# # Move of the routed-expert residual add from GpSimd to VectorE in the last pipelined stage, with the waits on the gather semaphores moved to match

A Trainium2 kernel in raw Bass, reviewed for correctness before it was run.

## The reference

~~~python
import numpy as np
import jax
import jax.numpy as jnp
def _softmax(x, axis=-1):
    return jax.nn.softmax(x, axis=axis)
def _gelu(x):
    return jax.nn.gelu(x, approximate=True)
def _silu(x):
    return jax.nn.silu(x)
def _sigmoid(x):
    return jax.nn.sigmoid(x)
def _layernorm(x, axis=-1, eps=1e-05):
    m = jnp.mean(x, axis=axis, keepdims=True)
    v = jnp.var(x, axis=axis, keepdims=True)
    return (x - m) / jnp.sqrt(v + eps)
def _scatter_add(tgt, idx, src, axis=0):
    return tgt.at[idx].add(src)
def _segment_sum(src, seg, n):
    return jax.ops.segment_sum(src, seg, n)
kernel_name = 'mk_flamingo_gated_d2_seqx_r8_c8ef26'
def setup_inputs(seed: int=0):
    np.random.seed(seed)
    _w = jnp.asarray
    def _rec_inputs():
        import jax
        import jax.numpy as jnp
        _rk = jax.random.key(seed)
        x = -0.0002928 + 1 * jax.random.normal(jax.random.fold_in(_rk, 1), (64, 64, 128), jnp.float32)
        _lenS = 64 - jax.random.randint(jax.random.fold_in(_rk, 7), (64,), 0, max(1, 64 // 4) + 1, jnp.int32)
        _lenS2 = 64 - jax.random.randint(jax.random.fold_in(_rk, 8), (64,), 0, max(1, 64 // 4) + 1, jnp.int32)
        _ctx_2048P = jax.random.normal(jax.random.fold_in(_rk, 11), (64, 16, 256), jnp.float32)
        _ctx_2048c = jax.random.dirichlet(jax.random.fold_in(_rk, 511), 0.3 * jnp.ones((16,), jnp.float32), (64, 64))
        _ctx_2048t = jnp.einsum('bsk,bkd->bsd', _ctx_2048c, _ctx_2048P)
        _ctx_2048t = _ctx_2048t * jax.lax.rsqrt(jnp.mean(jnp.square(_ctx_2048t)) + 1e-12) * 0.953939
        ctx_2048 = -0.000514642 + 1.00011 * (_ctx_2048t + 0.3 * jax.random.normal(jax.random.fold_in(_rk, 611), (64, 64, 256), jnp.float32))
        _validS = jnp.arange(64)[None, :] < _lenS[:, None]
        _validS2 = jnp.arange(64)[None, :] < _lenS2[:, None]
        _causal = jnp.tril(jnp.ones((64, 64), dtype=bool))
        mask_BxS2_if0 = jnp.where(jnp.ones((64, 64), dtype=bool), 4, 0).astype(jnp.int32)
        _g = jax.random.normal(jax.random.fold_in(_rk, 9001), (2, 2), jnp.float32)
        _g = jnp.sign(_g) * jnp.maximum(jnp.abs(_g), 1.0) + (_g == 0) * 1.0
        g_xattn = _g[0]
        g_ffn = _g[1]
        return (x, ctx_2048, mask_BxS2_if0, g_xattn, g_ffn)
    x, ctx_2048, mask_BxS2_if0, g_xattn, g_ffn = _rec_inputs()
    def _L0_xattn_setup():
        import jax, jax.numpy as jnp
        import numpy as np
        NUM_HEADS = 16
        key = jax.random.key(seed)
        ks = jax.random.split(key, 5)
        dim = 128
        B, N, N_c = (4, 128, 32)
        x = jax.random.normal(ks[0], (B, N, dim), dtype=jnp.float32)
        context = jax.random.normal(ks[1], (B, N_c, 2 * dim), dtype=jnp.float32)
        w_qkv = jax.random.normal(ks[2], (3 * dim, dim), dtype=jnp.float32) * 0.02
        w_proj = jax.random.normal(ks[3], (dim, dim), dtype=jnp.float32) * 0.02
        b_proj = jax.random.normal(ks[4], (dim,), dtype=jnp.float32) * 0.02
        return {'x': x, 'context': context, 'w_qkv': w_qkv, 'w_proj': w_proj, 'b_proj': b_proj}
    _L0_xattn_all = _L0_xattn_setup()
    _L0_xattn_in = {k: v for k, v in _L0_xattn_all.items() if k in ('w_qkv', 'w_proj', 'b_proj')}
    del _L0_xattn_all
    def _L0_ffn_setup():
        import jax, jax.numpy as jnp
        import numpy as np
        H = 128
        I = 256
        E = 8
        B, S = (2, 128)
        def _swiglu(x, wg, wu, wd):
            return jax.nn.silu(x @ wg) * (x @ wu) @ wd
        key = jax.random.key(seed)
        ks = jax.random.split(key, 8)
        sc_h = 1.0 / np.sqrt(H)
        sc_i = 1.0 / np.sqrt(I)
        return {'hidden_states': jax.random.normal(ks[0], (B, S, H), jnp.float32), 'gate_w': jax.random.normal(ks[1], (H, E), jnp.float32) * sc_h, 'sh_gate': jax.random.normal(ks[2], (H, I), jnp.float32) * sc_h, 'sh_up': jax.random.normal(ks[3], (H, I), jnp.float32) * sc_h, 'sh_down': jax.random.normal(ks[4], (I, H), jnp.float32) * sc_i, 'rt_gate': jax.random.normal(ks[5], (E, H, I), jnp.float32) * sc_h, 'rt_up': jax.random.normal(ks[6], (E, H, I), jnp.float32) * sc_h, 'rt_down': jax.random.normal(ks[7], (E, I, H), jnp.float32) * sc_i}
    _L0_ffn_all = _L0_ffn_setup()
    _L0_ffn_in = {k: v for k, v in _L0_ffn_all.items() if k in ('gate_w', 'sh_gate', 'sh_up', 'sh_down', 'rt_gate', 'rt_up', 'rt_down')}
    del _L0_ffn_all
    def _L1_xattn_setup():
        import jax, jax.numpy as jnp
        import numpy as np
        B, L, P = (4, 512, 128)
        D_MODEL = 128
        D_GLOBAL = 256
        HEADDIM = 32
        EPSILON = 0.001
        RMS_EPS = 1e-05
        def rmsnorm(x, g, eps=RMS_EPS):
            var = jnp.mean(jnp.square(x), axis=-1, keepdims=True)
            return x * jax.lax.rsqrt(var + eps) * g
        def _hnet_depool(h, h_patch_full, patch_lens):
            h_patch = h_patch_full[..., :D_MODEL]
            bsz, plen = (h_patch.shape[0], h_patch.shape[1])
            seqlen = h.shape[1]
            logp = jnp.full((bsz, plen), -EPSILON, dtype=jnp.float32)
            bidx = jnp.cumsum(patch_lens, axis=1) - 1
            boundary_mask = jnp.zeros((bsz, seqlen), dtype=jnp.int32)
            boundary_mask = boundary_mask.at[jnp.arange(bsz)[:, None], bidx].set(1)
            dt = (-jnp.log(-jnp.expm1(logp))).astype(h_patch.dtype)
            x = h_patch / dt[..., None]
            n_heads = D_MODEL // HEADDIM
            A = -jnp.ones((n_heads,), dtype=jnp.float32)
            bcoef = jnp.exp(logp).astype(h_patch.dtype)
            x4 = x.reshape(bsz, plen, n_heads, HEADDIM)
            a = jnp.exp(dt[:, :, None] * A[None, None, :])
            u = (dt * bcoef)[:, :, None, None] * x4
            a_b = jnp.broadcast_to(a[..., None], u.shape)
            def comb(lft, rgt):
                aL, uL = lft
                aR, uR = rgt
                return (aL * aR, uL * aR + uR)
            _, s = jax.lax.associative_scan(comb, (a_b, u), axis=1)
            depool = s.reshape(bsz, plen, D_MODEL)
            plug = jnp.clip(jnp.cumsum(boundary_mask, axis=1) - 1, 0, plen - 1)
            depool_out = depool[jnp.arange(bsz)[:, None], plug]
            return depool_out + h
        key = jax.random.key(seed)
        k1, k2, k3, k4 = jax.random.split(key, 4)
        embeds = jax.random.normal(k1, (B, L, D_MODEL), dtype=jnp.float32)
        patch_embeds = jax.random.normal(k2, (B, P, D_GLOBAL), dtype=jnp.float32)
        patch_lens = jnp.full((B, P), L // P, dtype=jnp.int64)
        W_in = jax.random.normal(k3, (D_MODEL, D_MODEL), dtype=jnp.float32) * 0.02
        b_in = jnp.zeros((D_MODEL,), dtype=jnp.float32)
        g_res = jnp.ones((D_MODEL,), dtype=jnp.float32)
        g_init = jnp.ones((D_GLOBAL,), dtype=jnp.float32)
        return {'embeds': embeds, 'patch_embeds': patch_embeds, 'patch_lens': patch_lens, 'W_in': W_in, 'b_in': b_in, 'g_res': g_res, 'g_init': g_init}
    _L1_xattn_all = _L1_xattn_setup()
    _L1_xattn_in = {k: v for k, v in _L1_xattn_all.items() if k in ('W_in', 'b_in', 'g_res', 'g_init')}
    del _L1_xattn_all
    def _L1_ffn_setup():
        import jax, jax.numpy as jnp
        import numpy as np
        TOP_K = 2
        key = jax.random.key(seed)
        ks = jax.random.split(key, 5)
        B, S, H, E = (2, 128, 128, 8)
        return {'hidden_states': jax.random.normal(ks[0], (B, S, H), dtype=jnp.float32), 'router_w': jax.random.normal(ks[1], (E, H), dtype=jnp.float32) * 0.02, 'router_b': jax.random.normal(ks[2], (E,), dtype=jnp.float32) * 0.02, 'expert_w': jax.random.normal(ks[3], (E, H, H), dtype=jnp.float32) * 0.02, 'expert_b': jax.random.normal(ks[4], (E, H), dtype=jnp.float32) * 0.02}
    _L1_ffn_all = _L1_ffn_setup()
    _L1_ffn_in = {k: v for k, v in _L1_ffn_all.items() if k in ('router_w', 'router_b', 'expert_w', 'expert_b')}
    del _L1_ffn_all
    return {'x': x, 'ctx_2048': ctx_2048, 'mask_BxS2_if0': mask_BxS2_if0, 'g_xattn': g_xattn, 'g_ffn': g_ffn, 'L0_xattn_w_qkv': _L0_xattn_in['w_qkv'], 'L0_xattn_w_proj': _L0_xattn_in['w_proj'], 'L0_xattn_b_proj': _L0_xattn_in['b_proj'], 'L0_ffn_gate_w': _L0_ffn_in['gate_w'], 'L0_ffn_sh_gate': _L0_ffn_in['sh_gate'], 'L0_ffn_sh_up': _L0_ffn_in['sh_up'], 'L0_ffn_sh_down': _L0_ffn_in['sh_down'], 'L0_ffn_rt_gate': _L0_ffn_in['rt_gate'], 'L0_ffn_rt_up': _L0_ffn_in['rt_up'], 'L0_ffn_rt_down': _L0_ffn_in['rt_down'], 'L1_xattn_W_in': _L1_xattn_in['W_in'], 'L1_xattn_b_in': _L1_xattn_in['b_in'], 'L1_xattn_g_res': _L1_xattn_in['g_res'], 'L1_xattn_g_init': _L1_xattn_in['g_init'], 'L1_ffn_router_w': _L1_ffn_in['router_w'], 'L1_ffn_router_b': _L1_ffn_in['router_b'], 'L1_ffn_expert_w': _L1_ffn_in['expert_w'], 'L1_ffn_expert_b': _L1_ffn_in['expert_b']}
def reference(x, ctx_2048, mask_BxS2_if0, g_xattn, g_ffn, L0_xattn_w_qkv, L0_xattn_w_proj, L0_xattn_b_proj, L0_ffn_gate_w, L0_ffn_sh_gate, L0_ffn_sh_up, L0_ffn_sh_down, L0_ffn_rt_gate, L0_ffn_rt_up, L0_ffn_rt_down, L1_xattn_W_in, L1_xattn_b_in, L1_xattn_g_res, L1_xattn_g_init, L1_ffn_router_w, L1_ffn_router_b, L1_ffn_expert_w, L1_ffn_expert_b):
    import jax
    import jax.numpy as jnp
    def _L0_xattn_ref(x, context, w_qkv, w_proj, b_proj):
        import jax, jax.numpy as jnp
        import numpy as np
        NUM_HEADS = 16
        B, N, C = x.shape
        H = NUM_HEADS
        D = C // H
        scale = D ** (-0.5)
        qkv = (x @ w_qkv.T).reshape(B, N, 3, H, D).transpose(2, 0, 3, 1, 4)
        q, k, v = (qkv[0], qkv[1], qkv[2])
        N_c = context.shape[1]
        kv = context.reshape(B, N_c, 2, H, D).transpose(2, 0, 3, 1, 4)
        extra_k, extra_v = (kv[0], kv[1])
        k = jnp.concatenate([extra_k, k], axis=2)
        v = jnp.concatenate([extra_v, v], axis=2)
        dtype = q.dtype
        attn = jnp.einsum('bhnd,bhmd->bhnm', q * scale, k).astype(jnp.float32)
        attn = jax.nn.softmax(attn, axis=-1).astype(dtype)
        out = jnp.einsum('bhnm,bhmd->bhnd', attn, v)
        out = out.transpose(0, 2, 1, 3).reshape(B, N, C)
        return out @ w_proj.T + b_proj
    def _L0_ffn_ref(hidden_states, gate_w, sh_gate, sh_up, sh_down, rt_gate, rt_up, rt_down):
        import jax, jax.numpy as jnp
        import numpy as np
        H = 128
        I = 256
        E = 8
        B, S = (2, 128)
        def _swiglu(x, wg, wu, wd):
            return jax.nn.silu(x @ wg) * (x @ wu) @ wd
        b, s, h = hidden_states.shape
        x = hidden_states.reshape(-1, h)
        logits = x @ gate_w
        top_val = jnp.max(logits, axis=-1, keepdims=True)
        top_id = jnp.argmax(logits, axis=-1)
        score = jax.nn.sigmoid(top_val)
        xs = x * score
        g = jnp.einsum('th,ehi->eti', xs, rt_gate)
        u = jnp.einsum('th,ehi->eti', xs, rt_up)
        act = jax.nn.silu(g) * u
        y = jnp.einsum('eti,eih->eth', act, rt_down)
        onehot = jax.nn.one_hot(top_id, E, dtype=x.dtype)
        routed = jnp.einsum('eth,te->th', y, onehot)
        shared = _swiglu(x, sh_gate, sh_up, sh_down)
        return (shared + routed).reshape(b, s, h)
    def _L1_xattn_ref(embeds, patch_embeds, patch_lens, W_in, b_in, g_res, g_init):
        import jax, jax.numpy as jnp
        import numpy as np
        B, L, P = (4, 512, 128)
        D_MODEL = 128
        D_GLOBAL = 256
        HEADDIM = 32
        EPSILON = 0.001
        RMS_EPS = 1e-05
        def rmsnorm(x, g, eps=RMS_EPS):
            var = jnp.mean(jnp.square(x), axis=-1, keepdims=True)
            return x * jax.lax.rsqrt(var + eps) * g
        def _hnet_depool(h, h_patch_full, patch_lens):
            h_patch = h_patch_full[..., :D_MODEL]
            bsz, plen = (h_patch.shape[0], h_patch.shape[1])
            seqlen = h.shape[1]
            logp = jnp.full((bsz, plen), -EPSILON, dtype=jnp.float32)
            bidx = jnp.cumsum(patch_lens, axis=1) - 1
            boundary_mask = jnp.zeros((bsz, seqlen), dtype=jnp.int32)
            boundary_mask = boundary_mask.at[jnp.arange(bsz)[:, None], bidx].set(1)
            dt = (-jnp.log(-jnp.expm1(logp))).astype(h_patch.dtype)
            x = h_patch / dt[..., None]
            n_heads = D_MODEL // HEADDIM
            A = -jnp.ones((n_heads,), dtype=jnp.float32)
            bcoef = jnp.exp(logp).astype(h_patch.dtype)
            x4 = x.reshape(bsz, plen, n_heads, HEADDIM)
            a = jnp.exp(dt[:, :, None] * A[None, None, :])
            u = (dt * bcoef)[:, :, None, None] * x4
            a_b = jnp.broadcast_to(a[..., None], u.shape)
            def comb(lft, rgt):
                aL, uL = lft
                aR, uR = rgt
                return (aL * aR, uL * aR + uR)
            _, s = jax.lax.associative_scan(comb, (a_b, u), axis=1)
            depool = s.reshape(bsz, plen, D_MODEL)
            plug = jnp.clip(jnp.cumsum(boundary_mask, axis=1) - 1, 0, plen - 1)
            depool_out = depool[jnp.arange(bsz)[:, None], plug]
            return depool_out + h
        h = rmsnorm(embeds, g_res)
        h = jnp.einsum('bld,ed->ble', h, W_in) + b_in
        h_patch = rmsnorm(patch_embeds, g_init)
        return _hnet_depool(h, h_patch, patch_lens)
    def _L1_ffn_ref(hidden_states, router_w, router_b, expert_w, expert_b):
        import jax, jax.numpy as jnp
        import numpy as np
        TOP_K = 2
        logits = jnp.einsum('bsh,eh->bse', hidden_states, router_w) + router_b
        routing_weights = jax.nn.softmax(logits, axis=-1)
        _, top_k_indices = jax.lax.top_k(routing_weights, TOP_K)
        E = router_w.shape[0]
        mask = jax.nn.one_hot(top_k_indices, E, dtype=hidden_states.dtype).sum(axis=-2)
        out = jnp.einsum('bse,ehd,bsd->bsh', mask, expert_w, hidden_states)
        out = out + jnp.einsum('bse,eh->bsh', mask, expert_b)
        return out
    x = x + jnp.tanh(g_xattn[0]) * _L0_xattn_ref(_layernorm(x, axis=-1), ctx_2048, L0_xattn_w_qkv, L0_xattn_w_proj, L0_xattn_b_proj)
    x = x + jnp.tanh(g_ffn[0]) * _L0_ffn_ref(_layernorm(x, axis=-1), L0_ffn_gate_w, L0_ffn_sh_gate, L0_ffn_sh_up, L0_ffn_sh_down, L0_ffn_rt_gate, L0_ffn_rt_up, L0_ffn_rt_down)
    x = x + jnp.tanh(g_xattn[1]) * _L1_xattn_ref(_layernorm(x, axis=-1), ctx_2048, mask_BxS2_if0, L1_xattn_W_in, L1_xattn_b_in, L1_xattn_g_res, L1_xattn_g_init)
    x = x + jnp.tanh(g_ffn[1]) * _L1_ffn_ref(_layernorm(x, axis=-1), L1_ffn_router_w, L1_ffn_router_b, L1_ffn_expert_w, L1_ffn_expert_b)
    return x
_drawn_inputs = setup_inputs
def setup_inputs(seed=0):
    import zlib
    import numpy as np
    out = dict(_drawn_inputs(seed))
    spreads = {'g_ffn': (-1.0, 0.6),
     'L1_xattn_b_in': (0.0, 0.1),
     'L1_xattn_g_res': (1.0, 0.2),
     'L1_xattn_g_init': (1.0, 0.2)}
    factors = {'L0_xattn_w_qkv': 3.692, 'L1_ffn_expert_b': 3.806}
    for name, (base, spread) in spreads.items():
        noise = np.random.default_rng([zlib.crc32(name.encode()), seed]).standard_normal(out[name].shape)
        drawn = base * np.exp(spread * noise) if base else spread * noise
        out[name] = jnp.asarray(drawn.astype(out[name].dtype))
    for name, factor in factors.items():
        out[name] = (out[name] * factor).astype(out[name].dtype)
    return out
~~~

## The kernel before

This version passed the check below.

Parts that the change does not touch are left out, as marked.

~~~python
from contextlib import ExitStack
import numpy as np
import concourse.bass as bass
from concourse import mybir
F32 = mybir.dt.float32
F16 = mybir.dt.float16
BF16 = mybir.dt.bfloat16
I32 = mybir.dt.int32
U32 = mybir.dt.uint32
ALU = mybir.AluOpType
ACT = mybir.ActivationFunctionType
AX = mybir.AxisListType
ds = bass.ds
P = 128
CREDIT = 2
TURN = 4
EPS = 1e-5
class Tile:
    def __init__(self, n, turn=None, unroll=TURN):
        self.n, self.turn = n, turn
        self.t = n if turn is None else n + unroll * turn
        self.pair = n // 2 if turn is None else n // 2 + unroll // 2 * turn
        self.quad = n // 4 if turn is None else n // 4 + turn
        self.par, self.slot = n % 2, n % 4
    def cols(self, width):
        return ds(self.t * width, width)
    def done(self, per_tile=1, event=0):
# ... lines 28 to 63 left out
def flamingo_gated_two_layers(nc, x, ctx_k, ctx_v_swapped, consts, gates, w_qkv, w_proj, b_proj, gate_w,
                              sh_gate_up, sh_down, rt_gate_up, rt_down, patch_mask, w_in, b_in, g_res, g_init,
                              router_w, router_b, expert_w, expert_b, out):
    NT = x.shape[1] // P
    D = P
    H, HD = 16, 8
    HG, G = 4, 4
    SEQ = 64
    E = 8
    FF = 256
    PAIRS = P // SEQ
    NS = (NT * P + E * (P - 1)) // P
    NS += -NS % TURN
    CT = 4
    NC = NT // CT
    EARLY = NC // 2
    LAGS = 6
    REGION = NT * P + P
    SPARE = NS - NT
    AHEAD = 3
    with ExitStack() as ctx:
        def sb(name, shape, dt=F32):
            return ctx.enter_context(nc.sbuf_tensor(name, shape, dt))
        def sem(name):
            return ctx.enter_context(nc.semaphore(name))
        X = sb("X", [P, NT * D])
        CK = sb("CK", [P, NT * D])
        CV = sb("CV", [P, NT * D])
        VALL = sb("VALL", [P, NT * D])
        CW = [P, P, P, P, E, E, NS, 1, SEQ, TURN * E]
        CO = [sum(CW[:i]) for i in range(len(CW))]
# ... lines 95 to 128 left out
        XNT = sb("XNT", [P, NT * P])
# ... lines 130 to 166 left out
        YS = sb("YS", [P, 4, D])
# ... lines 168 to 208 left out
        DP = CV
# ... lines 210 to 216 left out
        ROWS = E * REGION + SPARE * P
        sorted_x = nc.dram_tensor("sorted_x", (ROWS, D), F32).ap()
        sorted_y = nc.dram_tensor("sorted_y", (NS * P, D), F32).ap()
        PS = ctx.enter_context(nc.psum_tensor("PS", [P, 8, 512], F32))
# ... lines 221 to 245 left out
        TILE_CHUNKS = [(0, 2), (2, 8), (8, NT)]
# ... lines 247 to 263 left out
        S = {n: sem("a_" + n) for n in names.split()}
# ... lines 265 to 287 left out
        scattered = sem("scattered")
        for n in "gated lifted acted down added".split():
            S["h_" + n] = sem("h_" + n)
        xs_in = [sem(f"xs_in{c}") for c in range(4)]
        wst_in = [sem(f"wst_in{c}") for c in range(4)]
        for n in "turned turned_kept lifted gated acted down kept".split():
            S["e_" + n] = sem("e_" + n)
        stored = [sem(f"stored{c}") for c in range(4)]
        y_in = [sem(f"y_in{c}") for c in range(4)]
        squared = sem("squared")
        sq_summed = sem("sq_summed")
        swap_in = sem("swap_in")
        crms_step = sem("crms_step")
        plug_step = sem("plug_step")
        for n in "hp_ready depooled dp_kept plugged picked placed put".split():
            S["c_" + n] = sem("c_" + n)
        for n in ("x2 stats moments vars roots means shifts hn_ready hnT_done hnT_kept added mixed x3 stats2 moments2 "
                  "normed xnT_done xnT_kept routed choice spread mask_turned mask_kept masked "
                  "summed out_ready").split():
            S["l_" + n] = sem("l_" + n)
        out_done = sem("out_done")
        block = ctx.enter_context(nc.Block())
        def arrived(eng, sems, tile):
            if tile is not None and tile.turn is None:
                for c, (lo, _) in enumerate(TILE_CHUNKS):
                    if tile.n == lo:
                        eng.wait_ge(sems[c], 16 if c < 2 else 48)
                        eng.nop(nofuse=True)
        def zero_tails(eng, half):
            eng.wait_ge(tails_known, 1)
# ... lines 318 to 320 left out
        def quad_credit(eng, *entries):
            for name, per_quad in entries:
                eng.sem_inc(S[name], per_quad)
        def credit(eng, *entries):
            for name, per_tile in entries:
                eng.sem_inc(S[name], CREDIT * per_tile)
        @block.sync
        def _(sp):
# ... lines 329 to 345 left out
            def turn_stack(s):
                sp.wait_ge(S["hi_ready"], s.done())
                sp.wait_ge(S["lo_ready"], s.done())
                sp.wait_ge(S["scored_t"], s.freed(4, 3, back=16))
                sp.nop(nofuse=True)
                sp.dma_start_transpose(qc[:, s.slot], stack[:, s.par, 0, 0:H, :].rearrange("p h c -> p (h c)"))\
                    .then_inc(stack_turned[s.par], 16)
# ... lines 353 to 358 left out
                    sp.dma_start(qc[24:P:32, a.slot, :, :], mT[:, a.par, :]).then_inc(shift_placed[a.par], 16)
            walk(sp, NT, LAGS, step)
            zero_tails(sp, 0)
            sp.wait_ge(rows_known, 1)
            sp.wait_ge(spare_zero, 16)
            sp.wait_ge(tails_zero, 16 * E)
            sp.wait_ge(scattered, 16 * NT)
            def load_rows(stage):
                l = stage(0)
                if l:
                    if not (l.turn is None and l.n < 4):
                        sp.wait_ge(S["e_turned"], l.freed(back=4))
                    row = sp.value_load(rows_of[0:1, ds(l.t, 1)], min_val=0, max_val=ROWS - P)
                    sp.dma_start(xs[:, l.slot, :], sorted_x[ds(row, P)]).then_inc(xs_in[l.slot], 16)
            walk(sp, NS, 2, load_rows)
            def store_out(stage):
                o = stage(12)
                if o:
                    sp.wait_ge(S["l_out_ready"], o.done())
                    sp.dma_start(out[:, o.cols(D)], X[:, o.cols(D)]).then_inc(out_done, 16)
            walk(sp, NT, 12, store_out, looped=False)
            sp.wait_ge(out_done, 16 * NT)
        @block.gpsimd
        def _(pool):
            credit(pool, ("rstd_ready", 1), ("var_eps", 1), ("bias_added", 1), ("v_spread", 1),
                   ("v_half", 1), ("r_copied", 1), ("r_var_eps", 1))
            quad_credit(pool, ("k_score", 2), ("k_summed", 3))
            credit(pool, *((n, 1) for n in "l_x2 l_vars l_roots l_means l_shifts l_added".split()))
            pool.memset(idle[:], 0.0).then_inc(idle_zero, 1)
            pool.memset(halfneg[:], -0.5)
            pool.memset(epsc[:], EPS)
            pool.memset(two_eps[:, 0:1], EPS * EPS / (1 + EPS))
            pool.memset(two_eps[:, 1:2], EPS)
            pool.memset(minus[:], -1.0)
            pool.memset(halves[:], -0.5)
            pool.memset(b1[:], 0.0)
            pool.memset(stack[:, 0], 0.0).then_inc(pool_consts, 1)
            pool.wait_ge(pool_consts, 1)
            pool.memset(stack[:, 0, 1:3, 0:H, 24:25], 1.0).then_inc(pool_consts, 1)
            late_loads = ((shd, sh_down), (rdn, rt_down), (w1, expert_w), (winT, w_in), (gres, g_res),
                          (rw1, router_w), (rb1, router_b), *((b1[32 * k:32 * k + E], expert_b) for k in range(3)),
                          *((ginit4[:, q * D:q * D + D], g_init) for q in range(CT)),
                          *((binB4[:, q * D:q * D + D], b_in) for q in range(CT)))
            def sum_onehots(e):
                pool.wait_ge(S["k_ranked"], e.quad_done())
                pool.tensor_tensor(pairs[:], onehot[:, 0:2, :], onehot[:, 2:4, :], ALU.add).then_inc(S["k_summed"], 1)
                pool.wait_ge(S["k_summed"], e.quad_done(3, 0))
                pool.tensor_tensor(four[:], pairs[:, 0:1, :], pairs[:, 1:2, :], ALU.add).then_inc(S["k_summed"], 1)
                pool.wait_ge(S["k_summed"], e.quad_done(3, 1))
                pool.tensor_tensor(before[:], before[:], four[:], ALU.add).then_inc(S["k_summed"], 1)
            def step(stage):
                l, f, a, m, k, e, o = (stage(i) for i in (0, 1, 4, 7, 13, 14, 16))
                if m:
                    pool.wait_ge(S["r_moments"], m.done())
                    pool.tensor_tensor(ve2[:, m.par:m.par + 1], mv2[:, m.par, 1:2], epsc[:], ALU.add)\
# ... lines 414 to 418 left out
                if a:
# ... lines 420 to 424 left out
                    for half in range(2):
# ... lines 426 to 430 left out
                        pool.tensor_copy(vp[rows, a.par, half, :, 0:HD],
                                         XN2[rows, a.t, 0:D].rearrange("p (h d) -> p h d", h=H))
                        pool.tensor_copy(vp[rows, a.par, 1 - half, :, 0:HD],
                                         CV[rows, a.cols(D)].rearrange("p (h d) -> p h d", h=H))\
                            .then_inc(S["v_spread" if half else "v_half"], 1)
                    pool.wait_ge(S["v_spread"], a.done())
# ... lines 437 to 443 left out
                if f:
                    pool.wait_ge(S["normed"], f.done())
                    if f.turn is None and f.n == 0:
                        pool.wait_ge(weights_ready, 3)
                    xt = X[:, f.cols(D)]
                    pool.tensor_tensor(xt, xt, bproj[:], ALU.add).then_inc(S["bias_added"], 1)
                if k and k.n == NT - TURN - 1:
                    sum_onehots(k)
                if k and k.slot == 3 and k.n < NT - 2 * TURN:
                    pool.wait_ge(S["k_faded"], k.quad_done())
                    rows = XN2[:, 4 * k.quad:4 * k.quad + 4, :]
                    pool.tensor_scalar(score[:], faded[:], 0.5, 0.5, ALU.mult, ALU.add).then_inc(S["k_score"], 1)
                    pool.wait_ge(S["r_normed"], k.done())
# ... lines 457 to 461 left out
                if o:
                    pool.wait_ge(S["k_placed"], o.quad_done(2, 1))
                    pool.wait_ge(S["k_score"], o.quad_done(2, 1))
                    pool.indirect_dma_start(out=sorted_x,
                                            out_offset=bass.IndirectOffsetOnAxis(ap=posu[:, o.t:o.t + 1], axis=0),
                                            in_=XN2[:, o.t, :], in_offset=None).then_inc(scattered, 16)
                if l and l.n == 1:
                    pool.memset(vp[:], 1.0)
# ... lines 470 to 481 left out
            def load_weights_and_store(stage):
                l, d = stage(0), stage(6)
                if l:
                    if l.slot == 0:
                        pool.reg_mov(four_experts, pool.value_load(texp[0:1, ds(l.quad, 1)], min_val=0, max_val=E ** 4 - 1))
                    four = pool.snap(four_experts, min_val=0, max_val=E ** 4 - 1)
                    pool.reg_mov(expert_of, four // E ** l.slot % E)
                    expert = pool.snap(expert_of, min_val=0, max_val=E - 1)
                    if not (l.turn is None and l.n < 4):
                        pool.wait_ge(S["e_lifted"], l.freed(back=4))
                    pool.dma_start(wst[:, l.slot, :], rt_gate_up[:, ds(expert * (2 * FF), 2 * FF)]).then_inc(wst_in[l.slot], 16)
                if d:
                    pool.wait_ge(S["e_kept"], d.done())
                    pool.dma_start(sorted_y[ds(d.t * P, P)], YS[:, d.slot, :]).then_inc(stored[d.slot], 16)
            def crms_power(part):
                columns = part.stop - part.start
                pool.wait_ge(crms_step, 2)
                pool.tensor_tensor(crms[:, part], crms[:, part], halfneg[:].to_broadcast([P, columns]), ALU.pow)\
                    .then_inc(crms_step, 1)
            def context_scales(k):
                if k == 0:
                    pool.wait_ge(sq_summed, 2 * NC + 2)
                    for q in range(PAIRS):
                        pool.dma_start(ssv[SEQ * q:SEQ * q + SEQ, 1, :], ssv[SEQ * (1 - q):SEQ * (2 - q), 0, :])\
                            .then_inc(swap_in, 16)
                elif k == 3:
                    pool.wait_ge(swap_in, 32)
                    pool.tensor_tensor(crms[:], ssk[:], ssv[:, 1, :], ALU.add).then_inc(crms_step, 1)
                    pool.wait_ge(crms_step, 1)
                    pool.tensor_scalar(crms[:], crms[:], 0.5 / D, EPS, ALU.mult, ALU.add).then_inc(crms_step, 1)
                elif k == 4:
                    crms_power(slice(0, 2 * CT))
                elif k == 5:
                    crms_power(slice(2 * CT, 4 * CT))
            walk(pool, NS, 6, load_weights_and_store, drain=context_scales)
            def gather(t):
                pool.indirect_dma_start(out=XN2[:, t, 0:D], out_offset=None, in_=sorted_y,
                                        in_offset=bass.IndirectOffsetOnAxis(ap=places[:, t:t + 1], axis=0))\
                    .then_inc(y_in[t % 4], 16)
            pool.wait_ge(places_known, 1)
            for done in stored:
                pool.wait_ge(done, 16 * (NS // 4))
            for t in range(AHEAD):
                gather(t)
            def last_step(stage):
                x, v, f, a = (stage(i) for i in (0, 2, 4, 6))
                if x:
                    if x.t + AHEAD < NT:
                        gather(x.t + AHEAD)
                    if x.slot == 0:
                        pool.wait_ge(S["h_added"], Tile(x.quad).done())
                    pool.wait_ge(y_in[x.slot], 16 * (x.quad + 1))
                    pool.tensor_tensor(X[:, x.cols(D)], X[:, x.cols(D)], XN2[:, x.t, 0:D], ALU.add)\
                        .then_inc(S["l_x2"], 1)
                if v or a:
                    turn = v.done() if v else a.done() + 4
                    both = slice(0 if v else 1, 2 if a else 1)
                    par = (v or a).par
                    if v:
                        pool.wait_ge(S["l_moments"], v.done())
                        pool.wait_ge(S["l_hn_ready"], v.freed())
                    if a:
                        pool.wait_ge(S["l_moments2"], a.done())
                        pool.wait_ge(S["l_normed"], a.freed())
                    pool.tensor_tensor(vv[:, par, both], mm[:, par, both, 1], two_eps[:, both], ALU.add)\
                        .then_inc(S["l_vars"], 1)
                    pool.tensor_tensor(nm[:, par, both], mm[:, par, both, 0], minus[:, both], ALU.mult)\
                        .then_inc(S["l_means"], 1)
                    pool.wait_ge(S["l_vars"], turn)
                    pool.tensor_tensor(roots[:, par, both], vv[:, par, both], halves[:, both], ALU.pow)\
                        .then_inc(S["l_roots"], 1)
                    pool.wait_ge(S["l_means"], turn)
                    pool.wait_ge(S["l_roots"], turn)
                    pool.tensor_tensor(shifts[:, par, both], nm[:, par, both], roots[:, par, both], ALU.mult)\
                        .then_inc(S["l_shifts"], 1)
                if f:
                    pool.wait_ge(S["l_hn_ready"], f.done())
                    if f.slot == 0:
                        pool.wait_ge(S["c_put"], Tile(f.quad).done())
                    pool.tensor_tensor(X[:, f.cols(D)], X[:, f.cols(D)], DP[:, f.cols(D)], ALU.add)\
                        .then_inc(S["l_added"], 1)
                if x and x.t == 2:
                    crms_power(slice(4 * CT, NT))
            walk_flat(NT, 12, last_step)
        @block.scalar
        def _(act):
            credit(act, ("xnT_kept", 1), ("exped", 4), ("on_kept", 1), ("hi_ready", 1), ("v_kept", 1),
                   ("max_kept", 1), ("o_kept", 1), ("ctx_hi", 1), ("q_kept", 1), ("ctx_kept", 1),
                   ("r_xnT_kept", 1))
            quad_credit(act, ("k_faded", 1))
            credit(act, ("h_gated", 2), ("e_turned_kept", 1), ("e_gated", 1), ("c_hp_ready", 1),
                   ("l_hn_ready", 1), ("l_hnT_kept", 1), ("l_normed", 1), ("l_xnT_kept", 1), ("l_mask_kept", 1))
            act.wait_ge(gate_in, 16)
            nc.scalar.activation(tgate[:], gate[:], ACT.Tanh).then_inc(gates_ready, 1)
            def ctx_hi(f):
                arrived(act, ck_in, f)
                act.wait_ge(S["ctx_turned"], f.freed())
                nc.scalar.copy(parts(f.par, 2, 8, 0, 16).rearrange("p h (c d) -> p h c d", c=2),
                               twice_over(CK[:, f.cols(D)].rearrange("p (h d) -> p h d", h=H)))\
                    .then_inc(S["ctx_hi"], 1)
            def exp_chunk(b, j):
# ... lines 583 to 585 left out
            def step(stage):
# ... lines 587 to 622 left out
                if f:
# ... lines 624 to 629 left out
                    last.then_inc(S["hi_ready"], 1)
                    nc.scalar.copy(XN2[:, ds(f.t, 1), 0:D], PS[:, 4, 3 * P:4 * P].unsqueeze(1)).then_inc(S["v_kept"], 1)
                if l:
                    if l.turn is None and l.n == 0:
# ... lines 634 to 637 left out
                if c:
                    act.wait_ge(S["r_xnT_done"], c.done())
                    nc.scalar.copy(XNT[:, c.cols(P)], PS[:, 6, 2 * P:3 * P]).then_inc(S["r_xnT_kept"], 1)
                if b:
                    act.wait_ge(S["o_turned"], b.freed())
# ... lines 643 to 715 left out
            def last_step(stage):
                l, f, n, b, m = (stage(i) for i in (3, 4, 7, 8, 10))
                if l:
                    act.wait_ge(S["l_hnT_done"], l.freed())
                    act.wait_ge(S["l_shifts"], l.done())
                    nc.scalar.activation(hn[:, l.par, :], X[:, l.cols(D)], ACT.Identity,
                                         bias=shifts[:, l.par, 0:1], scale=roots[:, l.par, 0:1]).then_inc(S["l_hn_ready"], 1)
                if n:
                    act.wait_ge(S["l_xnT_done"], n.freed())
                    act.wait_ge(S["l_shifts"], n.done() + 4)
                    nc.scalar.activation(xn[:, n.par, :], X[:, n.cols(D)], ACT.Identity, bias=shifts[:, n.par, 1:2],
                                         scale=roots[:, n.par, 1:2]).then_inc(S["l_normed"], 1)
                if f:
                    act.wait_ge(S["l_mixed"], f.freed())
                    act.wait_ge(S["l_hnT_done"], f.done())
                    nc.scalar.copy(hnT[:, f.par, :], PS[:, 0, 0:P]).then_inc(S["l_hnT_kept"], 1)
                if b:
                    if not (b.turn is None and b.n < 2):
                        act.wait_ge(S["l_masked"], b.freed(back=4))
                    act.wait_ge(S["l_xnT_done"], b.done())
                    nc.scalar.copy(xnT4[:, b.slot, :], PS[:, 2, 0:P]).then_inc(S["l_xnT_kept"], 1)
                if m:
                    act.wait_ge(S["l_summed"], m.freed())
                    act.wait_ge(S["l_mask_turned"], m.done())
                    nc.scalar.copy(mask1T[:, m.par, :], bank16(0)[0:3 * 32, 512:512 + P]).then_inc(S["l_mask_kept"], 1)
            walk(act, NT, 12, last_step, early=filling, looped=False)
        @block.vector
        def _(dve):
            credit(dve, ("stats", 1), ("moments", 1), ("normed", 1), ("lo_ready", 1), ("ctx_stacked", 1),
                   ("k_kept", 1), ("maxed", 4), ("recip_ready", 1),
                   ("o_normed", 1), ("x_updated", 1), ("r_stats", 1), ("r_moments", 1), ("r_normed", 1))
            quad_credit(dve, ("k_choice", 5), ("k_placed", 2))
            credit(dve, ("h_acted", 2), ("h_added", 1), ("e_acted", 1), ("e_kept", 1),
                   *((n, 1) for n in ("c_dp_kept c_picked c_put l_stats l_moments l_x3 l_stats2 l_moments2 "
                                      "l_masked l_out_ready").split()), ("l_choice", 4))
            dve.sem_inc(sq_summed, 2)
            dve.memset(stack[:, 1], 0.0).then_inc(odd_stack, 1)
            dve.wait_ge(odd_stack, 1)
            dve.memset(stack[:, 1, 1:3, 0:H, 24:25], 1.0).then_inc(odd_stack, 1)
            def first_weights():
                dve.wait_ge(qkv_in, 16)
                dve.tensor_scalar(wqkv[:, 0:D], wqkv[:, 0:D], float(HD) ** -0.5, None, ALU.mult).then_inc(qkv_ready, 1)
                dve.wait_ge(consts_in, 16)
                dve.tensor_copy(ident16[:], identf).then_inc(weights_ready, 1)
            def other_weights():
                dve.wait_ge(weights_in, 48)
                dve.wait_ge(gates_ready, 1)
                dve.tensor_scalar(bproj[:], bproj[:], tgate[:, 0:1], None, ALU.mult).then_inc(weights_ready, 1)
                dve.tensor_scalar(wproj[:], wproj[:], tgate[:, 0:1], None, ALU.mult).then_inc(weights_ready, 1)
            def sequence_ends():
                dve.wait_ge(mask_in, 16)
                dve.memset(onesf[:], 1.0).then_inc(ends_step, 1)
                dve.tensor_copy(pm[:, 0, :], pm_i[:]).then_inc(ends_step, 1)
                dve.wait_ge(ends_step, 2)
                dve.tensor_tensor_scan(pm[:, 1, :], onesf[0:SEQ, 0:SEQ], pm[:, 0, :], -1.0, ALU.mult, ALU.add)\
                    .then_inc(ends_step, 1)
                dve.wait_ge(ends_step, 3)
                dve.tensor_scalar(pm[:, 2, :], pm[:, 1, :], 0.0, float(SEQ), ALU.is_lt, ALU.mult).then_inc(ends_step, 1)
                dve.wait_ge(ends_step, 4)
                dve.tensor_tensor(ends16[:, 0, :], pm[:, 1, :], pm[:, 2, :], ALU.add).then_inc(ends_step, 1)
                dve.tensor_copy(ends16[:, 1, :], place_no[0:SEQ]).then_inc(ends_step, 1)
            no8 = exp_no8.unsqueeze(1).to_broadcast([P, TURN, E])
# ... lines 778 to 801 left out
            def place(k):
                dve.wait_ge(S["k_ranked"], k.quad_done())
                dve.tensor_tensor(mine[:], ranks, onehot[:], ALU.mult).then_inc(S["k_placed"], 1)
                dve.wait_ge(S["k_placed"], k.quad_done(2, 0))
                dve.tensor_reduce(posu[:, ds(k.quad * TURN, TURN)], mine[:], AX.X, ALU.max).then_inc(S["k_placed"], 1)
                if k.turn is None and k.n >= NT - 2 * TURN:
                    dve.wait_ge(S["k_faded"], k.quad_done())
                    rows = XN2[:, 4 * k.quad:4 * k.quad + 4, :]
                    dve.tensor_scalar(score[:], faded[:], 0.5, 0.5, ALU.mult, ALU.add).then_inc(S["k_score"], 1)
                    dve.wait_ge(S["r_normed"], k.done())
# ... lines 812 to 818 left out
            def step(stage):
# ... lines 820 to 823 left out
                if l:
                    arrived(dve, x_in, l)
                    dve.bn_stats(st[:, l.par, :], X[:, l.cols(D)]).then_inc(S["stats"], 1)
                if m:
                    dve.wait_ge(S["bias_added"], m.done())
                    dve.wait_ge(S["projected"], m.done())
                    dve.tensor_tensor(X[:, m.cols(D)], PS[:, 6, P:2 * P], X[:, m.cols(D)], ALU.add)\
                        .then_inc(S["x_updated"], 1)
                if g and g.slot == 3:
# ... lines 833 to 837 left out
                if m:
                    dve.wait_ge(S["x_updated"], m.done())
                    dve.nop(nofuse=True)
                    dve.bn_stats(str_[:, m.par, :], X[:, m.cols(D)]).then_inc(S["r_stats"], 1)
                if l:
                    dve.wait_ge(S["stats"], l.done())
                    dve.nop(nofuse=True)
                    dve.bn_aggr(mv[:, l.par, :], st[:, l.par, :]).then_inc(S["moments"], 1)
                if l and l.turn is None and l.n == 0:
                    first_weights()
# ... lines 848 to 897 left out
            def shared_add(c):
                dve.wait_ge(S["h_down"], Tile(c).done())
                xc = X[:, c * CT * D:(c + 1) * CT * D]
                dve.tensor_tensor(xc, PS[:, down_bank(c), :], xc, ALU.add).then_inc(S["h_added"], 1)
            def products_in_drain(k):
                if k == 0:
# ... lines 904 to 1018 left out
            def sorted_step(stage):
                l, s, d = stage(0), stage(3), stage(5)
                if d:
                    dve.wait_ge(S["e_down"], d.done())
                    if not (d.turn is None and d.n < 4):
                        dve.wait_ge(stored[d.slot], 16 * d.quad)
                    dve.tensor_copy(YS[:, d.slot, :], PS[:, 6 + d.par, 0:D]).then_inc(S["e_kept"], 1)
                if s:
# ... lines 1027 to 1056 left out
                        patch_no[rows], None, ALU.is_equal)
                last.then_inc(S["c_picked"], 1)
            def depooled(c):
                f = Tile(c)
                if c == 0:
                    dve.wait_ge(late_ready, 6)
                dve.wait_ge(S["c_placed"], f.freed())
                dve.wait_ge(S["c_depooled"], f.done())
                dve.tensor_tensor(dp[:, f.par, :], PS[:, 7, :], ginit4[:], ALU.mult).then_inc(S["c_dp_kept"], 1)
            def put_down(c):
                dve.wait_ge(S["c_placed"], Tile(c).done())
                dve.tensor_tensor(DP[:, c * CT * D:(c + 1) * CT * D], PS[:, 3, :], binB4[:], ALU.add)\
                    .then_inc(S["c_put"], 1)
            def filling(s):
                if s == 0:
                    dve.wait_ge(S["e_down"], Tile(NS - 1).done())
                if 1 <= s <= NC:
                    shared_product(EARLY + (s - 1) // 2, (s - 1) % 2)
                    put_down(s - 1)
                if s < NC:
                    depooled(s)
                    pick_plugs(s)
                if s % 2 == 0 and 2 <= s <= NC:
                    shared_add(EARLY + s // 2 - 1)
            def last_step(stage):
                w, a, r, m, o = (stage(i) for i in (1, 6, 9, 10, 12))
                if w:
                    dve.wait_ge(S["l_x2"], w.done())
                    dve.bn_stats(st[:, w.par, :], X[:, w.cols(D)]).then_inc(S["l_stats"], 1)
                if a:
                    dve.wait_ge(S["l_added"], a.done())
                    dve.wait_ge(S["l_mixed"], a.done())
                    dve.tensor_tensor(X[:, a.cols(D)], PS[:, 1, 0:D], X[:, a.cols(D)], ALU.add).then_inc(S["l_x3"], 1)
                if w:
                    dve.wait_ge(S["l_shifts"], w.freed())
                    dve.wait_ge(S["l_stats"], w.done())
                    dve.nop(nofuse=True)
                    dve.bn_aggr(mm[:, w.par, 0, :], st[:, w.par, :]).then_inc(S["l_moments"], 1)
                if a:
                    dve.wait_ge(S["l_x3"], a.done())
                    dve.nop(nofuse=True)
                    dve.bn_stats(str_[:, a.par, :], X[:, a.cols(D)]).then_inc(S["l_stats2"], 1)
                if r:
                    dve.wait_ge(S["l_routed"], r.done())
                    dve.nop(nofuse=True)
                    dve.max(mx8[:, r.par, :], PS[:, 3, 0:E]).then_inc(S["l_choice"], 1)
                if a:
                    dve.wait_ge(S["l_shifts"], a.freed() + 4)
                    dve.wait_ge(S["l_stats2"], a.done())
                    dve.nop(nofuse=True)
                    dve.bn_aggr(mm[:, a.par, 1, :], str_[:, a.par, :]).then_inc(S["l_moments2"], 1)
                if r:
                    dve.wait_ge(S["l_choice"], r.done(4, 0))
                    dve.nop(nofuse=True)
                    dve.max_index(ix8[:, r.par, :], mx8[:, r.par, :], PS[:, 3, 0:E]).then_inc(S["l_choice"], 1)
                if m:
                    dve.wait_ge(S["l_spread"], m.done())
                    dve.wait_ge(S["l_summed"], m.freed())
                    dve.tensor_tensor(z[:, m.par], PS[:, 4:6, :].rearrange("p b (e t) -> p (b e) t", t=P),
                                      xnT4[:, m.slot, :].unsqueeze(1).to_broadcast([P, E, P]), ALU.mult)\
                        .then_inc(S["l_masked"], 1)
                if r:
                    both = [P, 2, E]
                    dve.wait_ge(S["l_choice"], r.done(4, 1))
                    dve.tensor_tensor(picked[:, r.par], exp_no.unsqueeze(1).to_broadcast(both),
                                      ix8[:, r.par, 0:2].unsqueeze(2).to_broadcast(both), ALU.is_equal)\
                        .then_inc(S["l_choice"], 1)
                if o:
                    dve.wait_ge(S["l_summed"], o.done())
                    dve.tensor_tensor(X[:, o.cols(D)], PS[:, 6 + o.par, 0:D], X[:, o.cols(D)], ALU.add)\
                        .then_inc(S["l_out_ready"], 1)
                if r:
                    dve.wait_ge(S["l_mask_turned"], r.freed())
                    dve.wait_ge(S["l_spread"], r.freed())
                    dve.wait_ge(S["l_choice"], r.done(4, 2))
                    copies = [P, 3 * 32 // E, E]
                    dve.tensor_tensor(mask1[:, r.par, :].rearrange("p (c e) -> p c e", e=E),
                                      picked[:, r.par, 0:1, :].to_broadcast(copies),
                                      picked[:, r.par, 1:2, :].to_broadcast(copies), ALU.add).then_inc(S["l_choice"], 1)
            walk(dve, NT, 12, last_step, lead=filling, looped=False)
        @block.tensor
        def _(pe):
            credit(pe, ("xnT_done", 1), ("qkv_done", 1), ("qk_turned", 1), ("ctx_turned", 1), ("scored", 4),
                   ("max_turned", 1), ("scored_t", 4), ("averaged", 4), ("o_turned", 1), ("on_turned", 1),
                   ("projected", 1), ("r_xnT_done", 1), ("r_routed", 1))
            quad_credit(pe, ("k_ranked", 1))
            credit(pe, *((n, 1) for n in ("h_down e_turned e_lifted e_down c_plugged c_depooled c_placed l_hnT_done "
                                          "l_mixed l_xnT_done l_routed l_spread l_mask_turned l_summed").split()),
                   ("h_lifted", 2))
            def keep_busy(times, bank):
# ... lines 1147 to 1214 left out
            def shared_down(c):
# ... lines 1216 to 1221 left out
                pe.wait_ge(S["h_acted"], Tile(c).done(2, 1))
                pe.wait_ge(S["h_added"], Tile(c).freed(back=2 if c < EARLY else 1))
                for q in range(CT):
                    for i in range(2):
# ... lines 1226 to 1257 left out
            def step(stage):
# ... lines 1259 to 1373 left out
                if rt:
                    if past in (6, 7, 8):
                        keep_busy(4, 4)
                    pe.wait_ge(S["r_normed"], rt.done())
                    nc.tensor.transpose(PS[:, 6, 2 * P:3 * P], XN2[:, rt.t, 0:D], identf).then_inc(S["r_xnT_done"], 1)
                if b:
                    average(b, 2)
# ... lines 1381 to 1386 left out
            def sorted_step(stage):
# ... lines 1388 to 1390 left out
                if f:
                    pe.wait_ge(S["e_turned_kept"], f.freed())
                    pe.wait_ge(xs_in[f.slot], 16 * (f.quad + 1))
                    nc.tensor.transpose(PS[:, f.par, 0:P], xs[:, f.slot, 0:D], identf).then_inc(S["e_turned"], 1)
                if s:
                    pe.wait_ge(S["e_acted"], s.freed())
                    pe.wait_ge(wst_in[s.slot], 16 * (s.quad + 1))
                    pe.wait_ge(S["e_turned_kept"], s.done())
                    for i in range(4):
# ... lines 1400 to 1444 left out
            def filling(s):
                if s == 0:
                    pe.wait_ge(S["h_added"], Tile(EARLY - 1).done())
                    shared_lift(EARLY, 0)
                if 1 <= s <= NC:
# ... lines 1450 to 1457 left out
                if s == NC + 1:
                    pe.wait_ge(S["c_put"], Tile(NC - 1).done())
                    pe.wait_ge(S["h_added"], Tile(NC - 1).done())
            pe.wait_ge(bias_ready, 20)
            pe.wait_ge(late_ready, 8)
            def last_step(stage):
                f, s, b, r, m, y = (stage(i) for i in (4, 5, 8, 9, 10, 11))
                if r:
                    pe.wait_ge(S["l_choice"], r.freed(4, 1, back=4))
                    pe.wait_ge(S["l_xnT_kept"], r.done())
                    nc.tensor.matmul(PS[:, 3, 0:E], xnT4[:, r.slot, :], rw1[:, 0:E], start=True, stop=False)
                    nc.tensor.matmul(PS[:, 3, 0:E], ones16[:], rbs[:], start=False, stop=True)\
                        .then_inc(S["l_routed"], 1)
                if m:
                    pe.wait_ge(S["l_masked"], m.freed(back=1))
                    pe.wait_ge(S["l_choice"], m.done(4, 3))
                    for e in range(E):
                        last = nc.tensor.matmul(PS[:, 4 + e // 4, e % 4 * P:e % 4 * P + P],
# ... lines 1476 to 1493 left out
                if y:
                    pe.wait_ge(S["l_out_ready"], y.freed())
                    pe.wait_ge(S["l_masked"], y.done())
                    for e in range(E):
                        nc.tensor.matmul(PS[:, 6 + y.par, 0:D], z[:, y.par, e, :], w1[:, e * D:e * D + D],
# ... lines 1499 to 1508 left out
def constants(ns):
# ... lines 1510 to 1517 left out
    region[0] = np.tile(np.arange(8) * 33 * P, 4)
# ... lines 1519 to 1521 left out
def kernel(**inputs):
# ... lines 1523 to 1559 left out
    args = [nc.dram_tensor(k, v.shape, _mybir.dt.from_np(v.dtype), kind="ExternalInput").ap() for k, v in arrays.items()]
    args.append(nc.dram_tensor("out_dram", (128, nt * 128), _mybir.dt.float32, kind="ExternalOutput").ap())
# ... lines 1562 to 1565 left out
~~~

## The change

The add that folds the gathered expert output `XN2` into the residual `X` leaves the GpSimd stream and runs on VectorE, which needs the result next for its layer-norm statistics. GpSimd keeps issuing the indirect gathers. Each gather now first waits for the previous gather on the same `y_in` semaphore, a wait the old add supplied implicitly. VectorE waits on `h_added` and `y_in` itself, and the independent `l_x3` add sits between the new add and `bn_stats` to cover its latency. One cross-engine hop per tile goes away, and GpSimd has less elementwise work.

~~~diff
--- before.py
+++ after.py
@@ -382,9 +382,9 @@
         def _(pool):
             credit(pool, ("rstd_ready", 1), ("var_eps", 1), ("bias_added", 1), ("v_spread", 1),
                    ("v_half", 1), ("r_copied", 1), ("r_var_eps", 1))
             quad_credit(pool, ("k_score", 2), ("k_summed", 3))
-            credit(pool, *((n, 1) for n in "l_x2 l_vars l_roots l_means l_shifts l_added".split()))
+            credit(pool, *((n, 1) for n in "l_vars l_roots l_means l_shifts l_added".split()))
             pool.memset(idle[:], 0.0).then_inc(idle_zero, 1)
             pool.memset(halfneg[:], -0.5)
             pool.memset(epsc[:], EPS)
             pool.memset(two_eps[:, 0:1], EPS * EPS / (1 + EPS))
@@ -514,8 +514,10 @@
                 elif k == 5:
                     crms_power(slice(2 * CT, 4 * CT))
             walk(pool, NS, 6, load_weights_and_store, drain=context_scales)
             def gather(t):
+                if t >= 4:
+                    pool.wait_ge(y_in[t % 4], 16 * (t // 4))
                 pool.indirect_dma_start(out=XN2[:, t, 0:D], out_offset=None, in_=sorted_y,
                                         in_offset=bass.IndirectOffsetOnAxis(ap=places[:, t:t + 1], axis=0))\
                     .then_inc(y_in[t % 4], 16)
             pool.wait_ge(places_known, 1)
@@ -527,13 +529,8 @@
                 x, v, f, a = (stage(i) for i in (0, 2, 4, 6))
                 if x:
                     if x.t + AHEAD < NT:
                         gather(x.t + AHEAD)
-                    if x.slot == 0:
-                        pool.wait_ge(S["h_added"], Tile(x.quad).done())
-                    pool.wait_ge(y_in[x.slot], 16 * (x.quad + 1))
-                    pool.tensor_tensor(X[:, x.cols(D)], X[:, x.cols(D)], XN2[:, x.t, 0:D], ALU.add)\
-                        .then_inc(S["l_x2"], 1)
                 if v or a:
                     turn = v.done() if v else a.done() + 4
                     both = slice(0 if v else 1, 2 if a else 1)
                     par = (v or a).par
@@ -746,9 +743,9 @@
                    ("o_normed", 1), ("x_updated", 1), ("r_stats", 1), ("r_moments", 1), ("r_normed", 1))
             quad_credit(dve, ("k_choice", 5), ("k_placed", 2))
             credit(dve, ("h_acted", 2), ("h_added", 1), ("e_acted", 1), ("e_kept", 1),
                    *((n, 1) for n in ("c_dp_kept c_picked c_put l_stats l_moments l_x3 l_stats2 l_moments2 "
-                                      "l_masked l_out_ready").split()), ("l_choice", 4))
+                                      "l_masked l_out_ready l_x2").split()), ("l_choice", 4))
             dve.sem_inc(sq_summed, 2)
             dve.memset(stack[:, 1], 0.0).then_inc(odd_stack, 1)
             dve.wait_ge(odd_stack, 1)
             dve.memset(stack[:, 1, 1:3, 0:H, 24:25], 1.0).then_inc(odd_stack, 1)
@@ -1080,14 +1077,20 @@
                     shared_add(EARLY + s // 2 - 1)
             def last_step(stage):
                 w, a, r, m, o = (stage(i) for i in (1, 6, 9, 10, 12))
                 if w:
-                    dve.wait_ge(S["l_x2"], w.done())
-                    dve.bn_stats(st[:, w.par, :], X[:, w.cols(D)]).then_inc(S["l_stats"], 1)
+                    dve.wait_ge(S["h_added"], Tile(w.quad).done())
+                    dve.wait_ge(y_in[w.slot], 16 * (w.quad + 1))
+                    dve.tensor_tensor(X[:, w.cols(D)], X[:, w.cols(D)], XN2[:, w.t, 0:D], ALU.add)\
+                        .then_inc(S["l_x2"], 1)
                 if a:
                     dve.wait_ge(S["l_added"], a.done())
                     dve.wait_ge(S["l_mixed"], a.done())
                     dve.tensor_tensor(X[:, a.cols(D)], PS[:, 1, 0:D], X[:, a.cols(D)], ALU.add).then_inc(S["l_x3"], 1)
+                if w:
+                    dve.wait_ge(S["l_x2"], w.done())
+                    dve.nop(nofuse=True)
+                    dve.bn_stats(st[:, w.par, :], X[:, w.cols(D)]).then_inc(S["l_stats"], 1)
                 if w:
                     dve.wait_ge(S["l_shifts"], w.freed())
                     dve.wait_ge(S["l_stats"], w.done())
                     dve.nop(nofuse=True)
~~~

## The check

The check is the build for the chip, then a run in the instruction-level simulator with its race detector on. The run must end, and the outputs must be finite and agree with the reference within bounds. The ways it can end:

A. it passes
B. a data race: two accesses to the same memory (SBUF, PSUM or DRAM) that nothing orders, a PSUM bank conflict among them
C. a semaphore race: a wait that different increments can meet, or an increment or clear that is not ordered with a wait and can change what the wait sees
D. deadlock or hang: instructions wait on each other for ever, whether the build finds the cycle, the simulator stops, or the run times out
E. NaN or inf turns up in an output or on the way
F. wrong values: finite, but they differ from the reference by more than the check allows
G. a read of memory that was never written or still holds another tile's data, or an access out of bounds
H. the build refuses the kernel: no space, an operand or instruction that the hardware rules do not allow, or a check of the builder such as low-precision accumulation
I. the chip stops the program with an error

## The review, before the run

**`y_in` counts (least trusted).** `gather(t)` increments `y_in[t % 4]` by 16. VectorE waits for `16 * (w.quad + 1)`, which is the completion of gather `w.t`.

GpSimd at step p issues gather p+3, whose semaphore was last used by gather p-1. By then GpSimd's latest holds on VectorE are `l_moments` for tile p-3 and `l_moments2` for tile p-7, which reach VectorE step p-1 at most. VectorE may therefore not yet have waited for tile p-1 when gather p+3 starts counting on the same semaphore.

The Trainium skill's page on DMA bandwidth and descriptors warns that two transfers in flight on one semaphore can fill each other's count. The new `pool.wait_ge(y_in[t % 4], 16 * (t // 4))` closes this. For t=4 it demands 16, so gather 0 has landed in full; for t=31 it demands 112, which is seven gathers. Increments on each semaphore are thus totally ordered, and a late VectorE wait only sees a larger value. Compute semaphores such as `bias_added` already run ahead of their waiters in the same way. In-flight depth stays at four, as before.

**Residual `X`.**
- The previous writer is `shared_add` on VectorE. The new add waits on `h_added` for `Tile(w.quad).done()`, so the same-engine read-after-write has a semaphore.
- Those adds precede the wait in program order. The late ones are issued in `filling(2)` to `filling(8)`, while quad 4 is first needed at step 17.
- The next reader is `bn_stats`, after `dve.wait_ge(S["l_x2"], w.done())`.
- ScalarE's `hn` read is reached through `l_stats`, `l_moments` and `l_shifts`.
- GpSimd's `DP` add waits on `l_hn_ready`, and `l_x3` waits on `l_added`. No second writer is left unordered.

**`XN2`.** Each tile has its own slice, and gather t is its only writer in this stage. VectorE reads it after `y_in`. No later write reuses the slice, and the gates before the first gather (`places_known`, `stored`) are unchanged. The last four gathers are still waited for by VectorE, so none is left in flight past its use.

**`l_x2`.** The credit of 2 moves from the GpSimd list to the VectorE list, together with the increments. There is one increment per tile against one wait per tile, and the visible code has no other waiter.

**Deadlock.** VectorE step s needs gather s-1, issued at the start of GpSimd step s-4 or in the prologue. It formerly needed `l_x2` from GpSimd step s-1, so the new dependency is strictly earlier. The gather's own wait needs only a DMA to finish.

`bn_stats` for w now follows the `l_added` and `l_mixed` waits for a = s-6. `bn_aggr` for w already followed them, so `l_moments` depends on nothing new. Those waits reach back to GpSimd step s-2 and TensorE step s-1. GpSimd's `l_moments` wait at step p asks for VectorE step p-1, which needs `l_added` from GpSimd step p-3. There is no cycle.

**`st`, `mm`, `shifts`.** `st[:, w.par, :]` is written and read on VectorE, with `l_stats` between. `mm` reuse is still held by `l_shifts` at `w.freed()`. The GpSimd arithmetic on `vv`, `nm`, `roots` and `shifts` is untouched.

**`crms`.** The third `crms_power` call still runs at the end of GpSimd step 2, after the `l_moments` wait for tile 0, so its place is effectively unchanged.

**Operands and shapes.** Both inputs are SBUF fp32 `[P, D]` starting at partition 0, so the different-quadrant hazard on the skill's VectorE page does not arise. `looped=False` gives plain integer `w.t`, `w.slot` and `w.quad`, so list indexing into `y_in` works. No PSUM bank is involved in the moved add.

**Numerics.** The add is the same fp32 add in the same place in the chain. Nothing new is read uninitialised.

The remaining doubt is whether the race detector accepts a DMA semaphore that can move past a pending wait. The ordered increments argue that it does.

Chances: A 87%, B 3%, C 5%, D 2%, E 0.5%, F 1%, G 0.5%, H 0.5%, I 0.5%.

Forecast: A.

## The result

The version passed the check.

## An earlier try

An earlier version of this change failed with a semaphore race:

~~~text
SemaphoreRace: Pool (I-1700) waits for semaphore $213 y_in0 >= 16, which can be met by Pool (I-1685) (incremented it to 16) and also by Pool (I-1697) (incremented it to 32): on hardware the wait may pass after either.
~~~

From that version to this one:

~~~diff
--- before.py
+++ after.py
@@ -509,33 +509,33 @@
                     pool.tensor_tensor(crms[:], ssk[:], ssv[:, 1, :], ALU.add).then_inc(crms_step, 1)
                     pool.wait_ge(crms_step, 1)
                     pool.tensor_scalar(crms[:], crms[:], 0.5 / D, EPS, ALU.mult, ALU.add).then_inc(crms_step, 1)
                 elif k == 4:
                     crms_power(slice(0, 2 * CT))
                 elif k == 5:
                     crms_power(slice(2 * CT, 4 * CT))
             walk(pool, NS, 6, load_weights_and_store, drain=context_scales)
             def gather(t):
+                if t >= 4:
+                    pool.wait_ge(y_in[t % 4], 16 * (t // 4))
                 pool.indirect_dma_start(out=XN2[:, t, 0:D], out_offset=None, in_=sorted_y,
                                         in_offset=bass.IndirectOffsetOnAxis(ap=places[:, t:t + 1], axis=0))\
                     .then_inc(y_in[t % 4], 16)
             pool.wait_ge(places_known, 1)
             for done in stored:
                 pool.wait_ge(done, 16 * (NS // 4))
             for t in range(AHEAD):
                 gather(t)
             def last_step(stage):
                 x, v, f, a = (stage(i) for i in (0, 2, 4, 6))
                 if x:
                     if x.t + AHEAD < NT:
                         gather(x.t + AHEAD)
-                    if x.t >= 1:
-                        pool.wait_ge(y_in[(x.t - 1) % 4], 16 * ((x.t - 1) // 4 + 1))
                 if v or a:
                     turn = v.done() if v else a.done() + 4
                     both = slice(0 if v else 1, 2 if a else 1)
                     par = (v or a).par
                     if v:
                         pool.wait_ge(S["l_moments"], v.done())
                         pool.wait_ge(S["l_hn_ready"], v.freed())
                     if a:
                         pool.wait_ge(S["l_moments2"], a.done())
~~~

## Which parts matter

Each of these was run through the same check:

- the change without its part at lines 531 to 535 (from `if x.slot == 0:`) of the kernel before: failed with a data race ("RaceCondition: Single-core race (core 0) / READ(X) without proper synchronization with prior op WRITE(X) which is Pool instruction #512, but this READ is only synchronized with Pool instructions through #505. / Prior Instruction I-1697 :  PL TensorTensor wait:S[y_in0]>=16 out=[dt.float32@X_set:[[4096, 128], [1, 128]]] in=[dt.float32@X_set:[[4096, 128], [1, 128]], dt.float32@VALL_set:[[4096, 128], [1, 128]]] op=AluOpType.add  update:S[l_x2]++1")
- the change without its part at lines 1084 to 1085 (from `dve.wait_ge(S["l_x2"], w.done())`) of the kernel before: deadlocked ("DeadlockException: Deadlock detected! / simulate(): machine quiescent with 6 timeline(s) still parked — deadlock: /   core 0 I-11962: parked on SemWait { wait: SyncWait { sync_type: semaphore, id: 191, ant_name: Some("h_acted"), wait_mode: sem_ge_imm, wait_value: Some(14), wait_reg: None }, receive_overhead_ns: 12 }")
- the change without its part at lines 1090 to 1090 (from `if w:`) of the kernel before: deadlocked ("DeadlockException: Deadlock detected! / simulate(): machine quiescent with 5 timeline(s) still parked — deadlock: /   core 0 I-11898: parked on SemWait { wait: SyncWait { sync_type: semaphore, id: 191, ant_name: Some("h_acted"), wait_mode: sem_ge_imm, wait_value: Some(14), wait_reg: None }, receive_overhead_ns: 12 }")

## Why

**One semaphore, two gathers.** `gather(t)` counts on `y_in[t % 4]`, so gathers 0 and 4 share `y_in[0]`. In the old kernel GpSimd ran `pool.wait_ge(y_in[x.slot], 16 * (x.quad + 1))` for tile 0 at its step 0. Gather 4 was issued at step 1, so that wait also kept the two gathers apart. Moving the add took this wait off GpSimd, and the change puts it back in front of the gather: `pool.wait_ge(y_in[t % 4], 16 * (t // 4))`.

The earlier try had the same threshold on the wrong side. At `x.t == 1` it issued gather 4 and then waited for `y_in[0] >= 16`. With t = x.t + 3, its `16 * ((x.t - 1) // 4 + 1)` equals `16 * (t // 4)`. Gathers 0 and 4 could therefore both be in flight, and the tool reported that `y_in0 >= 16` "can be met by" an increment to 16 and one to 32.

The Trainium skill's page "DMA: Bandwidth & Descriptors" gives the hardware reason. A later DMA's partial completions can fill an earlier one's count, so the wait may pass before the first transfer has landed.

With the wait first, gather 4 cannot start until gather 0 has counted its full 16. A late VectorE wait may find 32, but that value already implies gather 0. The pass shows that the detector accepts this.

**One add only.** VectorE's add waits for `h_added` and `y_in`, not for anything GpSimd does to `X`. When the GpSimd add was left in place, the check reported a data race: a read of `X` against the GpSimd `TensorTensor` that waits for `y_in0 >= 16`. Removing the old add is therefore part of the ordering.

**`l_x2` and `l_stats`.** Each must be produced before its wait in VectorE's own stream. The semaphores start with a credit of 2, and tile 0 waits for one more.
- Without the part at lines 1084 to 1085, the add of `XN2` into `X` is gone from both engines. The kept `dve.wait_ge(S["l_x2"], w.done())` has no increment beyond the credit, before or after it.
- Without the part at line 1090, `bn_stats` is gone, and `dve.wait_ge(S["l_stats"], w.done())` has no increment beyond the credit.

Both runs deadlocked, and both messages print a wait for `h_acted >= 14`, which is probably a consequence. VectorE would stop at step 1 with tile 0, while `shared_product(EARLY, 1)` comes in `filling(2)`, later in the same stream. `shared_down(EARLY)` on TensorE waits with `done(2, 1)`, which gives 14 for chunk 4. The bodies of `walk`, `done` and `shared_product` are left out, and the other parked waits are not printed, so this reading fits but is not proved.

**`h_added` on its own engine.** VectorE now waits for increments that it makes itself, so they must come earlier. Quad 4 is first needed at step 17 and `shared_add(4)` is in `filling(2)`. Quad 7 is needed at step 29 and `shared_add(7)` is in `filling(8)`.

**Numerics.** The same two fp32 operands are added at the same place in the chain.

**Not settled.** These were not run: `l_x2` credited in both lists or only on GpSimd, the new `nop`, the `h_added` wait left out, and the final version with only the gather wait removed. Nothing shown measures the speed.

## On a chip

The moved add reads two SBUF inputs on VectorE, and the Trainium skill's page "SBUF — State Buffer" says such an instruction contends with GpSimd instructions that read SBUF. Whether the move gains time on a chip therefore stays open; no hardware run or timing is shown.

## The review in hindsight

The forecast was right, and the deciding step was the first one. The review counted that gather p+3 reuses the semaphore of gather p-1, that VectorE may not yet have waited for tile p-1, and that the new wait stands before the gather. It checked the threshold at both ends, 16 for t=4 and 112 for t=31. The earlier try failed at exactly this place, so naming it the least trusted was apt.

The doubt it left at the end, whether the detector accepts a semaphore that moves past a pending wait, was answered by the pass for this kernel: its ordered increments are accepted. Its check that the late `shared_add` calls precede quad 4's first use at step 17 also closed the chance of VectorE waiting for itself. The runs show no flaw in the argument.

## What to carry to other kernels

When an instruction moves to another engine, list what its waits ordered besides its own operands; a consumer's wait may also have kept two DMAs on one semaphore apart. Put the replacement wait before the DMA that reuses the semaphore: the same threshold just after the gather was a semaphore race here. After the move, check that exactly one engine still does the work and that every wait on a semaphore which only the waiting engine raises has its increment earlier in that engine's stream. In a deadlock report, the printed wait may be a consequence, so look for the wait with no producer.
